# A change to a kernel

A Trainium2 kernel in raw Bass. Each change is traced through the code before it is run; then its result is given, and at the end why.

## The inputs

From the reference program:

~~~python
kernel_name = 'mk_vit_tower_cls_d1_tok_img1024_r4_459782'
~~~

The reference program's inputs, by name, type and shape:

~~~text
x: float32 [16, 96, 96, 3]
cls_tok: float32 [1, 1, 256]
L0_tok_W_proj: float32 [256, 768]
L0_tok_b_proj: float32 [256]
L0_tok_pos_emb: float32 [36, 256]
L0_attn_W_qkv: float32 [256, 768]
L0_attn_b_qkv: float32 [768]
L0_attn_W_out: float32 [256, 256]
L0_attn_b_out: float32 [256]
L0_ffn_w_red: float32 [256, 16]
L0_ffn_wg: float32 [8, 16]
L0_ffn_w1: float32 [8, 256, 1024]
L0_ffn_b1: float32 [8, 1024]
L0_ffn_w2: float32 [8, 1024, 256]
L0_ffn_b2: float32 [8, 256]
~~~

## The kernel

This version passes the check below. Parts that the changes do not touch are left out, as marked.

~~~python
from contextlib import ExitStack
import numpy as np
import concourse.bass as bass
from concourse import mybir
ALU = mybir.AluOpType
ACT = mybir.ActivationFunctionType
F32 = mybir.dt.float32
BF16 = mybir.dt.bfloat16
U32 = mybir.dt.uint32
I32 = mybir.dt.int32
AX = mybir.AxisListType
B, PATCHES, D, HEADS, DH = 16, 36, 256, 16, 16
S = PATCHES + 1
T = B * S
P = 128
NT = -(-T // P)
TP = NT * P
TAIL = T - (NT - 1) * P
PD = 768
KE = PD // P
KD = D // P
HH = HEADS // KD
HS = HH * S
PAIRS = B // 2
ROW_B = 64
ROWS = ROW_B + S
HQ = HEADS // 4
QS = HQ * S
ALLS = HEADS * S
GH = 3
CH = -(-HEADS // GH)
GS = GH * S
VW = DH + 1
VI = HEADS * VW
HALF = T // 2
HALF_T = -(-HALF // P)
E, F = 8, 1024
FT = F // P
OVF = (T + E * (P - 1)) // P - E
RING = 4
FIRST = D + 2 * P
EPS = 1e-5
WARM = 5
NOROW = 1024
APART = 1024
BY_PE = 3
EARLY = 3
ROW = 2 * D + 128
ONCHIP = 2
_F = {}
_at = 0
for _name, _n in (("ident", P), ("kmask", HQ), ("vmask", 2 * HEADS), ("revidx", E), ("revval", NT * E),
                  ("thr", OVF), ("tri", E * E), ("tilenum", OVF), ("tilerow", OVF), ("pow", 2), ("tok", NT), ("norow", 1),
                  ("patch", NT), ("bqk", 2 * D // P), ("bv", D // P), ("boutc", D // P)):
    _F[_name] = (_at, _at + _n)
    _at += _n
NF = _at
_B = {}
_at = 0
for _name, _n in (("seat", ROW_B), ("causal", HS), ("ones", P), ("before", P), ("base", NT * E)):
    _B[_name] = (_at, _at + _n)
    _at += _n
NB = _at
PROJ_AT = {-(-min(P * (j + 1), T) // (2 * S)) - 1 + 3: j for j in range(NT)}
STEPS = max(PROJ_AT) + 1
LAST = PAIRS - 1
SPLIT = ((0, 32), (32, S))
VALUES_AT = (0, 1, 2, 2, 6)
DV = D + E
def constants():
    cf = np.zeros((P, NF), np.float32)
    p = np.arange(P)
    def put(name, v):
        a, b = _F[name]
        cf[:, a:b] = v
    put("ident", np.eye(P))
    put("kmask", p[:, None] // DH % HQ == np.arange(HQ)[None])
    put("vmask", p[:, None] // S == (np.arange(2 * HEADS) % HEADS % GH)[None])
    put("revidx", E - np.arange(E)[None])
    tok = p[:, None] + P * np.arange(NT)[None]
    put("revval", ((tok < T)[:, :, None] * (E - np.arange(E))[None, None]).reshape(P, -1))
    put("thr", P * (1 + np.arange(OVF))[None])
    put("tri", (np.arange(E)[:, None] >= np.arange(E)[None]).reshape(1, -1))
    put("tilenum", np.arange(OVF)[None])
    put("tilerow", APART + P * (1 + np.arange(OVF))[None])
    put("tok", tok)
    put("norow", NOROW)
    put("pow", np.array([[-0.5, 0.5]]))
    put("patch", (tok < T) & (tok % S > 0))
    cb = np.zeros((P, NB), np.float32)
    def putb(name, v):
        a, b = _B[name]
        cb[:, a:b] = v
    row = p[:, None] % ROW_B
    putb("seat", (row < S) & (row == np.arange(ROW_B)[None]))
    causal = np.where((np.arange(S)[None] <= row) | (row >= S), 0.0, -1e30)
    putb("causal", np.tile(causal, (1, HH)))
    putb("ones", 1.0)
    putb("before", p[:, None] < p[None])
    putb("base", np.tile(APART // P * (1 + np.arange(E)), NT)[None])
    slot = np.arange(ONCHIP * P)
    iota = (APART * (1 + slot // P) + slot % P).astype(np.float32).reshape(1, ONCHIP * P)
    return cf, cb.astype(np.dtype("bfloat16")), iota
def vit_tower(nc, embed_in, places_in, b_proj, w_qkv, w_out, w_out_t, b_out, wg, w_red_t, w1, b1, w2, b2,
              cf_d, cb_d, iota_d, out):
    ctx = ExitStack()
    with ctx:
        def sb(name, shape, dt=F32):
            return ctx.enter_context(nc.sbuf_tensor(name, shape, dt))
        def sem(name):
            return ctx.enter_context(nc.semaphore(name))
        slot_d = nc.dram_tensor("slot_scratch", [(E + 1) * APART, ROW], F32, kind="Internal").ap()
        of_expert = slot_d[APART:, :].rearrange("(e a) n -> a e n", a=APART)
        v_d = nc.dram_tensor("v_scratch", [TP, D], F32, kind="Internal").ap()
        cf = sb("cf", [P, NF])
        cb = sb("cb", [P, NB], BF16)
        def C(name):
            a, b = _F[name]
            return cf[:, a:b]
        def CB(name):
            a, b = _B[name]
            return cb[:, a:b]
# ... lines 123 to 136 left out
        wgs = sb("wgs", [E, 16])
        wgsq = sb("wgsq", [E, 16])
        wgn = sb("wgn", [E, 16])
        wgv = sb("wgv", [E, 4])
        wgnt = sb("wgnt", [16, E])
        wredt = sb("wredt", [16, D])
        wmean = sb("wmean", [16, 2])
        woutt = sb("woutt", [P, KD, D])
        Gc = wqkv[:, :, 3 * D:3 * D + E]
        WG = wout[:, :, D:D + E]
# ... lines 147 to 164 left out
        mv = sb("mv", [P, NT, 2])
        veps = sb("veps", [P, NT])
        rstd = sb("rstd", [P, NT])
        stats2 = sb("stats2", [P, NT, 6])
        mv2 = sb("mv2", [P, NT, 2])
        veps2 = sb("veps2", [P, NT])
        rstd2 = sb("rstd2", [P, NT])
        shift2 = sb("shift2", [P, NT])
        hz = sb("hz", [P, NT, ROW])
        nil = sb("nil", [P, ROW])
        xn = hz[:, :, D:2 * D]
        hG = h[:, :, D:D + E]
        one = nc.const_aps.tensor(1.0, (P, 1), BF16)
        hz_id = hz[:, :, :].bitcast(U32)[:, :, 2 * D]
        hz_score = hz[:, :, 2 * D + 1]
        lg = sb("lg", [P, NT, E])
        lmax = sb("lmax", [P, NT])
        prio = sb("prio", [P, NT, E])
        best = sb("best", [P, NT])
        hotb = sb("hotb", [P, NT, E], BF16)
        low = sb("low", [P, NT, E])
        elow = sb("elow", [P, NT, E])
        esum = sb("esum", [P, NT])
        rtmp = sb("rtmp", [P, NT, E])
        key = sb("key", [P, NT])
        keyu = sb("keyu", [P, NT], U32)
        over = sb("over", [P, E, OVF])
        novf = sb("novf", [P, E])
        cnt = sb("cnt", [P, E])
        pre = sb("pre", [P, E, E])
        incl = sb("incl", [P, E])
        excl = sb("excl", [P, E])
        tcmp = sb("tcmp", [P, OVF, E])
        teid = sb("teid", [P, OVF])
        meta = sb("meta", [P, 2 * OVF + 1], I32)
        orow = sb("orow", [P, OVF])
        obase = sb("obase", [P, OVF])
        obefore = sb("obefore", [P, OVF, E])
        spare = sb("spare", [P, 1])
        at = [0]
        def late(n):
            at[0] += n
            return early[:, at[0] - n:at[0]]
        rows = late(RING * ROW).rearrange("p (r n) -> p r n", r=RING)
        more = wide[:, NT * ONCHIP * P:NT * ONCHIP * P + (E - RING) * ROW].rearrange("p (r n) -> p r n", r=E - RING)
        gt = late(2 * FT * P).rearrange("p (b f n) -> p b f n", b=2, f=FT)
        xt = late(2 * KD * P).rearrange("p (b k n) -> p b k n", b=2, k=KD)
        yout = pos[:, 0:2, :]
        hsum = sb("hsum", [P, 2, D])
        def row_of(t):
            r = t % E
            return rows[:, r, :] if r < RING else more[:, r - RING, :]
# ... lines 217 to 221 left out
        ps = ctx.enter_context(nc.psum_tensor("ps", [P, 8, 512], F32))
        BP, BO, BZ = 4, 6, 7
        QK_BANK = ((3, 4, 0, 1), (7, 6, 7, 7))
        BC, BIN, BX = 3, 0, ((6, 5), (BZ, 4))
        PROJ_BANK = (BZ, BZ, BZ, 1, 2)
        cum = ps[:, BC, 0:NT * E]
        cntp = ps[:, BIN, 240:240 + E]
        wg_ps = ps[:, 6, 16:16 + KD * E].rearrange("p (c e) -> p c e", e=E)
        bo_ps = ps[:, 6, 40:40 + E]
        xg = hz[:, :, D:DV]
        def o_bank(u):
            return BO if u < LAST - 1 else LAST - u
        names = """loaded_rest loaded_pos loaded_bproj loaded_iota pos_ready loaded_cf loaded_cb loaded_wqkv loaded_wout
            loaded_bout loaded_b1 loaded_b2 loaded_wg loaded_wred
            embedded h_saved veps_ready rstd_ready xn_ready xnt_ps xnt_ready vrow_ps vrow_ready vrow_stored
            wg_sq wg_norm wgn_ready wgnt_ps wgnt_ready wred_ready g_ps bqs_ready
            qk_ps k0_ready k1_ready q0_ready q1_ready v_zeroed v_ready pads_ready wg_ready
            scores_ps shifted_ready lg_ready probs_ready probst_ps probst_ready o_ps o_ready ot_ps ot_ready
            hb_ready proj_ps veps2_ready rstd2_ready shift2_ready h2_ready z_pool z_act
            loaded_woutt gc_ready wg_ps hg_ready
            hot_ready keyu_ready esum_ready score_ready cum_ps place32_dve
            nil_ready slots_cleared ids_ready spread spill_cleared soon_ps soon0_ready soon1_ready count_ps count_ready hsum_ready
            xt_ps xt_ready hidden_ps gelu_ready y_ps y_ready
            meta_ready
            dve_chain""".split()
        q = {n: sem(n) for n in names}
        loaded_emb = [sem(f"loaded_emb{k}") for k in range(KE)]
        loaded_v = [sem(f"loaded_v{g}") for g in range(2)]
        loaded_w = [sem(f"loaded_w{r}") for r in range(RING)]
        scattered = [sem(f"scattered{b}") for b in range(2)]
        gathered = [sem(f"gathered{t}") for t in range(E)]
        block = ctx.enter_context(nc.Block())
        def tile_of(t):
            b1t = b1s[:, t, :] if t < E else b1o[:, t - E, :]
            b2t = b2s[:, t, :] if t < E else b2o[:, t - E, :]
            return t % RING, b1t, b2t
        @block.sync
        def _(sp):
            sp.dma_start(emb[:, 0, 0:FIRST], embed_in[0][:, 0:FIRST]).then_inc(loaded_emb[0], 16)
            sp.dma_start(emb[:, 0, FIRST:D + TP], embed_in[0][:, FIRST:D + TP]).then_inc(q["loaded_rest"], 16)
            for k in range(1, KE):
                sp.dma_start(emb[:, k, :], embed_in[k]).then_inc(loaded_emb[k], 16)
            sp.dma_start(pos[:, :, :], places_in).then_inc(q["loaded_pos"], 16)
            sp.dma_start(wqkv[:, :, 0:3 * D], w_qkv.rearrange("(k p) n -> p k n", p=P)).then_inc(q["loaded_wqkv"], 16)
# ... lines 266 to 268 left out
            def load_expert(t):
                r = t % RING
                if t >= RING:
                    sp.wait_ge(q["y_ps"], t - RING + 1)
                sp.dma_start(w1s[:, r, :, :], w1[t].rearrange("(k p) f -> p k f", p=P)).then_inc(loaded_w[r], 16)
                sp.dma_start(w2s[:, r, :, :], w2[t].rearrange("(k p) d -> p k d", p=P)).then_inc(loaded_w[r], 16)
            sp.dma_start(bout[:, :], b_out.partition_broadcast(P)).then_inc(q["loaded_bout"], 16)
            sp.wait_ge(q["nil_ready"], 2)
            sp.dma_start(of_expert[0:P, :, :], nil[:, :].unsqueeze(1).to_broadcast([P, E, ROW]))\
              .then_inc(q["slots_cleared"], 16)
            for g, (j0, j1) in enumerate(((0, HALF_T), (HALF_T, NT))):
# ... lines 280 to 292 left out
            for e in range(0, E, 2):
                sp.dma_start(b2s[:, e:e + 2, :], b2[e:e + 2].partition_broadcast(P)).then_inc(q["loaded_b2"], 16)
            sp.wait_ge(q["v_ready"], PAIRS)
            load_expert(RING - 1)
            def load_rows(t):
                sp.dma_start(row_of(t), of_expert[0:P, t, :]).then_inc(gathered[t], 16)
            sp.wait_ge(q["spread"], 16 * NT)
            for t in (*range(ONCHIP, RING), *range(ONCHIP), *range(RING, E)):
                load_rows(t)
# ... lines 302 to 305 left out
            with sp.If(n > 0):
                for t in range(E):
                    sp.wait_ge(gathered[t], 16)
                for i in range(OVF):
                    sp.dma_start(of_expert[(i + 1) * P:(i + 2) * P, :, :], nil[:, :].unsqueeze(1).to_broadcast([P, E, ROW]))\
                      .then_inc(q["spill_cleared"], 16)
                sp.wait_ge(q["spread"], 16 * 2 * NT)
            for i in range(OVF):
                with sp.If(n > i):
                    e = sp.value_load(meta[0:1, i:i + 1], min_val=0, max_val=E - 1)
                    row = sp.value_load(meta[0:1, OVF + i:OVF + i + 1], min_val=0, max_val=(E + 1) * APART - P)
                    r = (E + i) % RING
                    sp.wait_ge(q["y_ps"], E + i - RING + 1)
                    sp.dma_start(w1s[:, r, :, :],
                                 w1[bass.ds(e, 1)].rearrange("o (k p) f -> p (o k) f", p=P)).then_inc(loaded_w[r], 16)
                    sp.dma_start(w2s[:, r, :, :],
                                 w2[bass.ds(e, 1)].rearrange("o (k p) d -> p (o k) d", p=P)).then_inc(loaded_w[r], 16)
                    sp.dma_start(b1o[:, i, :],
                                 b1[:, bass.ds(e, 1), :].rearrange("p o f -> p (o f)")).then_inc(loaded_w[r], 16)
                    sp.dma_start(b2o[:, i, :], b2[bass.ds(e, 1)].partition_broadcast(P).rearrange("p o d -> p (o d)"))\
                      .then_inc(loaded_w[r], 16)
                    sp.wait_ge(scattered[i % 2], 16 * (i // 2 + 1))
                    sp.dma_start(row_of(E + i), slot_d[bass.ds(row, P), :]).then_inc(gathered[i], 16)
            for b in range(2):
                sp.wait_ge(scattered[b], 16 * E // 2)
        @block.scalar
        def _(act):
            act.wait_ge(loaded_emb[0], 16)
            act.dma_start(cf[:, :], cf_d).then_inc(q["loaded_cf"], 16)
            act.dma_start(wgs[:, :], wg).then_inc(q["loaded_wg"], 16)
            act.dma_start(wredt[:, :], w_red_t).then_inc(q["loaded_wred"], 16)
            act.dma_start(bproj[:, :], b_proj).then_inc(q["loaded_bproj"], 16)
            def save_turned(j):
                act.wait_ge(q["xnt_ps"], j + 1)
                nc.scalar.activation(xnt[:, :, j * P:(j + 1) * P],
                                     ps[:, 5 + 2 * (j % 2), 0:KD * P].rearrange("p (k n) -> p k n", k=KD),
                                     ACT.Copy).then_inc(q["xnt_ready"], 1)
            def save_values(j):
                act.wait_ge(q["vrow_ps"], j + 1)
                nc.scalar.activation(hz[:, j, 0:DV], ps[:, VALUES_AT[j], 0:DV], ACT.Copy).then_inc(q["vrow_ready"], 1)
            def second_rows(j):
                act.wait_ge(q["veps2_ready"], j + 1)
                nc.scalar.activation(hz[:, j, 0:D], ps[:, PROJ_BANK[j], 0:D], ACT.Copy)
                act.wait_ge(q["shift2_ready"], j - BY_PE + 1)
                nc.scalar.activation(hz[:, j, D:2 * D], ps[:, PROJ_BANK[j], 0:D], ACT.Identity,
                                     bias=shift2[:, j:j + 1], scale=rstd2[:, j:j + 1]).then_inc(q["z_act"], 1)
            def second_keys(a):
                act.wait_ge(q["qk_ps"], 4 * a + 2)
                for hd in range(HQ):
                    m = nc.scalar.activation(kbd[:, 1, a * B // 2:(a + 1) * B // 2, hd, :],
                                             ps[:, QK_BANK[a][1], 0:HALF].rearrange("p (b s) -> p b s", s=S),
                                             ACT.Identity, bias=bkm[:, hd:hd + 1], scale=C("kmask")[:, hd:hd + 1])
                m.then_inc(q["k1_ready"], 1)
            def second_queries(a):
                act.wait_ge(q["qk_ps"], 4 * a + 4)
                nc.scalar.activation(qt[:, 1, a * HALF:(a + 1) * HALF], ps[:, QK_BANK[a][3], 0:HALF],
                                     ACT.Identity, bias=bqs[:, 1:2], scale=DH ** -0.5).then_inc(q["q1_ready"], 1)
            def exponentials(u):
                act.wait_ge(q["shifted_ready"], u + 1)
                nc.scalar.activation(probs[:, u % 2, 0:ALLS], probs[:, u % 2, 0:ALLS], ACT.Exp).then_inc(q["probs_ready"], 1)
            save_turned(0)
# ... lines 367 to 371 left out
            for j in range(HALF_T, NT):
                save_turned(j)
            act.wait_ge(q["bqs_ready"], 1)
            act.wait_ge(q["pads_ready"], 1)
            second_keys(0)
            second_queries(0)
# ... lines 378 to 380 left out
            second_keys(1)
            act.wait_ge(q["loaded_cf"], 16)
            def save_output(u):
                act.wait_ge(q["ot_ps"], u + 1)
                for c in range(KD):
                    src = ps[:, o_bank(u), VI + c * ROWS:VI + c * ROWS + 2 * ROW_B].rearrange("p (a s) -> p a s", a=2)[:, :, 0:S]
                    nc.scalar.activation(ot[:, c, u * 2 * S:(u + 1) * 2 * S].rearrange("p (a s) -> p a s", a=2),
                                         src, ACT.Identity, bias=bv[:, c:c + 1]).then_inc(q["ot_ready"], 1)
            def save_probs(u):
                if u >= 2:
                    act.wait_ge(q["o_ps"], u - 1)
                for half in range(2):
                    act.wait_ge(q["probst_ps"], 2 * u + half + 1)
                    nc.scalar.activation(probst[:, u % 2, half * GH * ROWS:(half + 1) * GH * ROWS],
                                         ps[0:GS, BP + half, 0:GH * ROWS], ACT.Copy).then_inc(q["probst_ready"], 1)
            def weigh(j):
                act.wait_ge(q["rstd2_ready"], j + 1)
                nc.scalar.activation(elow[:, j, :], low[:, j, :], ACT.Exp, scale=rstd2[:, j:j + 1],
                                     accum_out=esum[:, j:j + 1]).then_inc(q["esum_ready"], 1)
# ... lines 400 to 408 left out
            for u in range(PAIRS - 2, PAIRS):
                save_output(u)
            act.wait_ge(q["hot_ready"], 1)
            for j in range(EARLY):
                weigh(j)
            for j in range(BY_PE, NT):
                second_rows(j)
            for t in range(ONCHIP):
                act.wait_ge(q["soon_ps"], KD * t + 1)
                nc.scalar.activation(xt[:, t, 0, :], ps[:, BX[t][0], 0:P], ACT.Copy).then_inc(q["soon0_ready"], 1)
            act.wait_ge(q["hot_ready"], 2)
            for j in range(EARLY, NT):
                weigh(j)
            nc.scalar.activation(spare[:, :], low[:, 0, 0:1], ACT.Gelu)
            act.wait_ge(q["loaded_b1"], 16)
            def gelu(t):
                b1t = tile_of(t)[1]
                if t >= 2:
                    act.wait_ge(q["y_ps"], t - 1)
                for f in range(FT):
                    if f % 4 == 0:
                        act.wait_ge(q["hidden_ps"], 2 * t + f // 4 + 1)
                    nc.scalar.activation(gt[:, t % 2, f, :],
                                         ps[:, 2 * (t % 2) + f // 4, (f % 4) * P:(f % 4 + 1) * P],
                                         ACT.Gelu, bias=b1t[:, f:f + 1]).then_inc(q["gelu_ready"], 1)
            for t in range(E):
                gelu(t)
            act.wait_ge(q["meta_ready"], 1)
            n = act.value_load(meta[0:1, 2 * OVF:2 * OVF + 1], min_val=0, max_val=OVF)
            for i in range(OVF):
                with act.If(n > i):
                    act.wait_ge(loaded_w[i % RING], 32 * 2 + 64)
                    gelu(E + i)
        @block.tensor
        def _(pe):
            def embed(k, j):
                return nc.tensor.matmul(ps[:, j, 0:D], emb[:, k, D + j * P:D + (j + 1) * P], emb[:, k, 0:D],
                                        start=(k == 0), stop=(k == KE - 1))
            for _ in range(WARM):
                nc.tensor.matmul(ps[:, BZ, :], one.to_broadcast([P, P]), one.to_broadcast([P, 2 * D]), start=True, stop=True)
            for k in range(KE - 3):
                pe.wait_ge(loaded_emb[k], 16)
                for j in range(NT):
                    if k == 0 and j == 2:
                        pe.wait_ge(q["loaded_rest"], 16)
                    embed(k, j)
                if k == 1:
                    pe.wait_ge(q["wgn_ready"], 1)
                    nc.tensor.transpose(ps[0:16, BZ, 0:E], wgn[:, :], ident[0:E, 0:E]).then_inc(q["wgnt_ps"], 1)
                if k == KE - 4:
                    pe.wait_ge(q["wgnt_ready"], 1)
                    pe.wait_ge(q["wred_ready"], 1)
                    for c in range(KD):
                        m = nc.tensor.matmul(ps[:, BZ, 16 + c * E:16 + (c + 1) * E], wredt[:, c * P:(c + 1) * P],
                                             wgnt[:, :], start=True, stop=True)
                    m.then_inc(q["g_ps"], 1)
            for k in range(KE - 3, KE):
                pe.wait_ge(loaded_emb[k], 16)
            for j in range(NT):
                for k in range(KE - 3, KE):
                    m = embed(k, j)
                m.then_inc(q["embedded"], 1)
                if j == NT - 2:
                    pe.wait_ge(q["gc_ready"], 1)
                    pe.wait_ge(q["loaded_woutt"], 16)
                    for c in range(KD):
                        for k in range(KD):
                            nc.tensor.matmul(wg_ps[:, c, :], woutt[:, k, c * P:(c + 1) * P], Gc[:, k, :],
                                             start=(k == 0), stop=(k == KD - 1))
                    pe.wait_ge(q["loaded_cf"], 16)
                    for k in range(KD):
                        m = nc.tensor.matmul(bo_ps, boutc[:, k:k + 1].to_broadcast([P, P]), Gc[:, k, :],
                                             start=(k == 0), stop=(k == KD - 1))
                    m.then_inc(q["wg_ps"], 1)
            def turn_normalised(j):
                pe.wait_ge(q["xn_ready"], j + 1)
                if j >= 2:
                    pe.wait_ge(q["xnt_ready"], j - 1)
                for k in range(KD):
                    m = nc.tensor.transpose(ps[:, 5 + 2 * (j % 2), k * P:(k + 1) * P], xn[:, j, k * P:(k + 1) * P], ident)
                m.then_inc(q["xnt_ps"], 1)
            def value_rows(j):
                pe.wait_ge(q["xnt_ready"], j + 1)
                if j < HALF_T:
                    pe.wait_ge(q["h_saved"], j + 1)
                elif j == HALF_T:
                    pe.wait_ge(q["vrow_ready"], HALF_T)
                else:
                    pe.wait_ge(q["wg_ready"], 1)
                for k in range(KD):
                    m = nc.tensor.matmul(ps[:, VALUES_AT[j], 0:DV], xnt[:, k, j * P:(j + 1) * P],
                                         wqkv[:, k, 2 * D:3 * D + E], start=(k == 0), stop=(k == KD - 1))
                m.then_inc(q["vrow_ps"], 1)
            def keys_or_queries(a, n):
                col = (D, D + P, 0, P)[n]
                for k in range(KD):
                    m = nc.tensor.matmul(ps[:, QK_BANK[a][n], 0:HALF], wqkv[:, k, col:col + P],
                                         xnt[:, k, a * HALF:(a + 1) * HALF], start=(k == 0), stop=(k == KD - 1))
                m.then_inc(q["qk_ps"], 1)
            def scores(u):
                bank = 2 * (u % 2)
# ... lines 510 to 550 left out
            pe.wait_ge(q["loaded_cb"], 16)
            pe.wait_ge(q["pads_ready"], 1)
            scores(0)
            keys_or_queries(1, 0)
            pe.wait_ge(q["vrow_ready"], NT)
            keys_or_queries(1, 1)
            def transposed(u):
                pe.wait_ge(q["probs_ready"], u + 1)
                for half in range(2):
                    if u >= 1:
                        pe.wait_ge(q["probst_ready"], 2 * (u - 1) + half + 1)
                    for g in range(GH):
                        at = (half * GH + g) * GS
                        m = nc.tensor.transpose(ps[0:GS, BP + half, g * ROWS:(g + 1) * ROWS],
                                                probs[:, u % 2, at:at + GS], ident[0:ROWS, 0:ROWS])
                    m.then_inc(q["probst_ps"], 1)
            def attend(u):
                pe.wait_ge(q["v_ready"], u + 1)
                if u == 0:
                    pe.wait_ge(q["k1_ready"], 2)
                elif u < LAST - 1:
                    pe.wait_ge(q["ot_ready"], KD * u)
# ... lines 573 to 582 left out
            def turned(u):
                pe.wait_ge(q["o_ready"], u + 1)
                for c in range(KD):
                    m = nc.tensor.transpose(ps[:, o_bank(u), VI + c * ROWS:VI + (c + 1) * ROWS],
                                            o[:, u % 2, c * P:(c + 1) * P], ident[0:ROWS, 0:ROWS])
                m.then_inc(q["ot_ps"], 1)
            def project(j):
                for k in range(KD):
                    m = nc.tensor.matmul(ps[:, PROJ_BANK[j], 0:DV], ot[:, k, j * P:(j + 1) * P], wout[:, k, :],
                                         start=(k == 0 and j < BY_PE), stop=(k == KD - 1))
                m.then_inc(q["proj_ps"], 1)
            def own_row(j):
                pe.wait_ge(q["hb_ready"], j + 1)
                pe.wait_ge(q["hg_ready"], j + 1)
                nc.tensor.matmul(ps[:, PROJ_BANK[j], 0:DV], ident, h[:, j, :], start=True, stop=False)
            def count_before(j0, j1):
                part = cum[:, j0 * E:j1 * E]
                nc.tensor.matmul(part, CB("ones"), CB("base")[:, j0 * E:j1 * E], start=True, stop=False)
                pe.wait_ge(q["hot_ready"], 1 if j0 == 0 else 2)
                for i in range(j1 - 1):
                    a = max(i + 1, j0)
                    nc.tensor.matmul(cum[:, a * E:j1 * E], CB("ones"),
                                     hotb[:, i, :].unsqueeze(1).to_broadcast([P, j1 - a, E]), start=False, stop=False)
                nc.tensor.matmul(part, CB("before"), hotb[:, j0:j1, :].rearrange("p j e -> p (j e)"),
                                 start=False, stop=True).then_inc(q["cum_ps"], 1)
            def dispatch(j):
                if j < BY_PE:
                    pe.wait_ge(q["z_pool"], j + 1)
                else:
                    pe.wait_ge(q["z_act"], j - BY_PE + 1)
                pe.wait_ge(q["place32_dve"], j + 1)
                for t in range(ONCHIP):
                    for k in range(KD):
                        m = nc.tensor.matmul(ps[:, BX[t][k], 0:P], hz[:, j, D + k * P:D + (k + 1) * P],
                                             place32[:, j, t * P:(t + 1) * P], start=(j == 0), stop=(j == NT - 1))
                        if j == NT - 1:
                            m.then_inc(q["soon_ps"], 1)
            for i in range(1, PAIRS):
# ... lines 621 to 624 left out
                if i == 1:
                    pe.wait_ge(q["k0_ready"], 2)
                    keys_or_queries(1, 2)
                if i >= 2:
                    attend(i - 2)
                if i == 2:
                    pe.wait_ge(q["q0_ready"], 2)
                    keys_or_queries(1, 3)
                if i in PROJ_AT:
                    j = PROJ_AT[i]
                    if j == 0:
                        pe.wait_ge(q["loaded_wout"], 16)
                        pe.wait_ge(q["q1_ready"], 2)
                    else:
                        pe.wait_ge(q["h2_ready"], j)
# ... lines 640 to 668 left out
            def turn_rows(t):
                pe.wait_ge(gathered[t % E], 16 * (t // E + 1))
                if t >= ONCHIP + 2:
                    pe.wait_ge(q["xt_ready"], t - ONCHIP - 1)
                for k in range(KD):
                    m = nc.tensor.transpose(ps[:, 6 + t % 2, k * P:(k + 1) * P],
                                            row_of(t)[:, D + k * P:D + (k + 1) * P], ident)
                m.then_inc(q["xt_ps"], 1)
# ... lines 677 to 694 left out
            def down(t):
                r = t % RING
                if t >= 2:
                    pe.wait_ge(q["y_ready"], t - 1)
                for f in range(FT):
                    if t == 1 and f == FT // 2:
                        turn_rows(2)
                    pe.wait_ge(q["gelu_ready"], FT * t + f + 1)
                    m = nc.tensor.matmul(ps[:, 4 + t % 2, 0:D], gt[:, t % 2, f, :], w2s[:, r, f, :],
                                         start=(f == 0), stop=(f == FT - 1))
                m.then_inc(q["y_ps"], 1)
# ... lines 706 to 720 left out
                with pe.If(n > i):
                    turn_rows(E + i)
                    hidden(E + i)
                    down(E + i)
        @block.vector
        def _(dve):
            chain = [0]
            def link(ins):
                chain[0] += 1
                ins.then_inc(q["dve_chain"], 1)
                dve.wait_ge(q["dve_chain"], chain[0])
            V = nc.vector
            V.memset(nil[:, 0:2 * D], 0.0)
            dve.wait_ge(q["loaded_cf"], 16)
            dve.wait_ge(q["loaded_wg"], 16)
            link(V.tensor_tensor(wgsq[:, :], wgs[:, :], wgs[:, :], ALU.mult))
            V.tensor_reduce(wgv[:, 0:1], wgsq[:, :], AX.X, ALU.add).then_inc(q["wg_sq"], 1)
            dve.wait_ge(q["wg_norm"], 1)
            link(V.tensor_scalar(wgv[:, 2:3], wgv[:, 1:2], 1e-4, None, ALU.max))
            link(V.reciprocal(wgv[:, 3:4], wgv[:, 2:3]))
            V.tensor_scalar(wgn[:, :], wgs[:, :], wgv[:, 3:4], None, ALU.mult).then_inc(q["wgn_ready"], 1)
            def norm_stats(src, st, m, ve, j, signal):
                link(V.bn_stats(st[:, j, :], src))
                link(V.bn_aggr(m[:, j, :], st[:, j, :]))
                V.tensor_scalar(ve[:, j:j + 1], m[:, j, 1:2], EPS, None, ALU.add).then_inc(signal, 1)
            def norm_apply(dst, src, m, rs, j):
                return V.tensor_scalar(dst, src, m[:, j, 0:1], rs[:, j:j + 1], ALU.subtract, ALU.mult)
            V.memset(nil[:, 2 * D + 1:ROW], 0.0).then_inc(q["nil_ready"], 1)
            V.tensor_copy(nil[:, :].bitcast(U32)[:, 2 * D:2 * D + 1], C("norow")).then_inc(q["nil_ready"], 1)
            V.tensor_copy(hz_id, C("tok")).then_inc(q["ids_ready"], 1)
            dve.wait_ge(q["loaded_wred"], 16)
            link(V.tensor_reduce(wmean[:, 0:1], wredt[:, :], AX.X, ALU.add))
            link(V.tensor_scalar(wmean[:, 1:2], wmean[:, 0:1], -1.0 / D, None, ALU.mult))
            V.tensor_scalar(wredt[:, :], wredt[:, :], wmean[:, 1:2], None, ALU.add).then_inc(q["wred_ready"], 1)
            dve.wait_ge(q["wgnt_ps"], 1)
            V.tensor_copy(wgnt[:, :], ps[0:16, BZ, 0:E]).then_inc(q["wgnt_ready"], 1)
            dve.wait_ge(q["g_ps"], 1)
            V.tensor_copy(Gc, ps[:, BZ, 16:16 + KD * E].rearrange("p (k e) -> p k e", e=E)).then_inc(q["gc_ready"], 1)
            V.tensor_scalar(bkm[:, :], C("kmask"), bqk[:, KD + 1:KD + 2], None, ALU.mult)
            V.tensor_scalar(bqs[:, :], bqk[:, 0:KD], DH ** -0.5, None, ALU.mult).then_inc(q["bqs_ready"], 1)
            dve.wait_ge(q["loaded_bproj"], 16)
            dve.wait_ge(q["loaded_pos"], 16)
            for j in range(NT):
                V.scalar_tensor_tensor(pos[:, j, :], bproj[:, :], C("patch")[:, j:j + 1], pos[:, j, :],
                                       ALU.mult, ALU.add).then_inc(q["pos_ready"], 1)
            for j in range(NT + 1):
                if j < NT:
# ... lines 768 to 770 left out
                    dve.wait_ge(q["h_saved"], j + 1)
                    norm_stats(h[:, j, 0:D], stats, mv, veps, j, q["veps_ready"])
                if j:
                    dve.wait_ge(q["rstd_ready"], j)
                    norm_apply(xn[:, j - 1, :], h[:, j - 1, 0:D], mv, rstd, j - 1).then_inc(q["xn_ready"], 1)
            def first_keys(a):
                dve.wait_ge(q["qk_ps"], 4 * a + 1)
                for hd in range(HQ):
                    m = V.tensor_scalar(kbd[:, 0, a * B // 2:(a + 1) * B // 2, hd, :],
                                        ps[:, QK_BANK[a][0], 0:HALF].rearrange("p (b s) -> p b s", s=S),
                                        bqk[:, KD:KD + 1], C("kmask")[:, hd:hd + 1], ALU.add, ALU.mult)
                m.then_inc(q["k0_ready"], 1)
            def first_queries(a):
                dve.wait_ge(q["qk_ps"], 4 * a + 3)
                V.tensor_scalar(qt[:, 0, a * HALF:(a + 1) * HALF], ps[:, QK_BANK[a][2], 0:HALF],
                                DH ** -0.5, bqs[:, 0:1], ALU.mult, ALU.add).then_inc(q["q0_ready"], 1)
            def softmax_top(u):
                s3 = ps[0:ROWS, 2 * (u % 2):2 * (u % 2) + 2, 0:2 * QS].rearrange("p r (h s) -> p r h s", s=S)
                dve.wait_ge(q["scores_ps"], u + 1)
                link(V.tensor_reduce(negmax[:, u % 2, :].rearrange("p (r h) -> p r h", r=2), s3, AX.X, ALU.max, negate=True))
                if u >= 2:
                    dve.wait_ge(q["probst_ps"], 2 * (u - 1))
                V.tensor_tensor(probs[:, u % 2, 0:ALLS].rearrange("p (r h s) -> p r h s", r=2, s=S), s3,
                                negmax[:, u % 2, :].rearrange("p (r h) -> p r h", r=2).unsqueeze(3)
                                .to_broadcast([ROWS, 2, HH, S]), ALU.add).then_inc(q["shifted_ready"], 1)
            def own_logits(j):
                dve.wait_ge(q["proj_ps"], j + 1)
                src = ps[:, PROJ_BANK[j], D:DV]
                if j < BY_PE:
                    dve.wait_ge(q["hg_ready"], j + 1)
                    V.tensor_tensor(lg[:, j, :], src, hG[:, j, :], ALU.add).then_inc(q["lg_ready"], 1)
                else:
                    V.tensor_copy(lg[:, j, :], src).then_inc(q["lg_ready"], 1)
            def second_norm(j):
                dve.wait_ge(q["proj_ps"], j + 1)
                src = ps[:, PROJ_BANK[j], 0:D]
                if j < BY_PE:
                    dve.wait_ge(q["hb_ready"], j + 1)
                    V.tensor_tensor(hz[:, j, 0:D], src, h[:, j, 0:D], ALU.add).then_inc(q["h2_ready"], 1)
                    dve.wait_ge(q["h2_ready"], j + 1)
                    src = hz[:, j, 0:D]
                norm_stats(src, stats2, mv2, veps2, j, q["veps2_ready"])
# ... lines 813 to 825 left out
            def keys(part, j0, j1):
                dve.wait_ge(q["hot_ready"], part + 1)
                dve.wait_ge(q["cum_ps"], part + 1)
                link(V.tensor_tensor(rtmp[:, j0:j1, :], cum[:, j0 * E:j1 * E].rearrange("p (j e) -> p j e", e=E),
                                     hotb[:, j0:j1, :], ALU.mult))
                link(V.tensor_reduce(key[:, j0:j1], rtmp[:, j0:j1, :], AX.X, ALU.add))
            def places(j0, j1):
                for j in range(j0, j1):
                    V.tensor_scalar(place32[:, j, :], iota[:, :], key[:, j:j + 1], None, ALU.is_equal)\
                        .then_inc(q["place32_dve"], 1)
            def scores_of(j0, j1):
                dve.wait_ge(q["esum_ready"], j1)
                V.reciprocal(hz_score[:, j0:j1], esum[:, j0:j1]).then_inc(q["score_ready"], 1)
            def weighted(u):
                o3 = ps[0:ROWS, o_bank(u), 0:VI].rearrange("p (h w) -> p h w", w=VW)
                dve.wait_ge(q["o_ps"], u + 1)
                link(V.reciprocal(rsum[:, u % 2, :], o3[:, :, DH:VW].rearrange("p h w -> p (h w)")))
                if u >= 2:
                    dve.wait_ge(q["ot_ps"], u - 1)
                V.tensor_tensor(o[:, u % 2, :].rearrange("p (h w) -> p h w", w=DH), o3[:, :, 0:DH],
                                rsum[:, u % 2, :].unsqueeze(2).to_broadcast([ROWS, HEADS, DH]), ALU.mult)\
                    .then_inc(q["o_ready"], 1)
            dve.wait_ge(q["wg_ps"], 1)
            V.tensor_copy(WG, wg_ps)
            V.tensor_copy(bo[:, :], bo_ps).then_inc(q["wg_ready"], 1)
            dve.wait_ge(q["bqs_ready"], 1)
            first_keys(0)
            first_queries(0)
# ... lines 854 to 900 left out
                link(V.tensor_tensor(pre[:, :, :], C("tri").rearrange("p (a b) -> p a b", b=E),
                                     novf[:, :].unsqueeze(1).to_broadcast([P, E, E]), ALU.mult))
                link(V.tensor_reduce(incl[:, :], pre[:, :, :], AX.X, ALU.add))
                link(V.tensor_tensor(tcmp[:, :, :], incl[:, :].unsqueeze(1).to_broadcast([P, OVF, E]),
                                     C("tilenum").unsqueeze(2).to_broadcast([P, OVF, E]), ALU.is_le))
# ... lines 906 to 910 left out
                link(V.scalar_tensor_tensor(orow[:, :], teid[:, :], float(APART), C("tilerow"), ALU.mult, ALU.add))
# ... lines 912 to 914 left out
            def rows_turned(t):
                dve.wait_ge(q["xt_ps"], t - ONCHIP + 1)
                dve.wait_ge(q["hidden_ps"], 2 * (t - 1))
                V.tensor_copy(xt[:, t % 2, :, :],
                              ps[:, 6 + t % 2, 0:D].rearrange("p (k n) -> p k n", k=KD))\
                    .then_inc(q["xt_ready"], 1)
            def result(t):
                b2t = tile_of(t)[2]
                score = row_of(t)[:, 2 * D + 1:2 * D + 2]
                dve.wait_ge(gathered[t % E], 16 * (t // E + 1))
                V.scalar_tensor_tensor(hsum[:, t % 2, :], b2t, score, row_of(t)[:, 0:D],
                                       ALU.mult, ALU.add).then_inc(q["hsum_ready"], 1)
                dve.wait_ge(q["hsum_ready"], t + 1)
                dve.wait_ge(q["y_ps"], t + 1)
                if t >= 2:
                    dve.wait_ge(scattered[t % 2], 16 * (t // 2))
                V.scalar_tensor_tensor(yout[:, t % 2, :], ps[:, 4 + t % 2, 0:D], score,
                                       hsum[:, t % 2, :], ALU.mult, ALU.add).then_inc(q["y_ready"], 1)
# ... lines 933 to 943 left out
            dve.wait_ge(q["meta_ready"], 1)
            n = dve.value_load(meta[0:1, 2 * OVF:2 * OVF + 1], min_val=0, max_val=OVF)
            for i in range(OVF):
                with dve.If(n > i):
                    rows_turned(E + i)
                    result(E + i)
        @block.gpsimd
        def _(pool):
            pool.memset(qt[:, :, T:TP], 0.0)
            pool.memset(hz[:, :, 2 * D + 2:ROW], 0.0)
            pool.memset(ot[:, :, T:TP], 0.0)
            pool.memset(probs[:, :, ALLS:CH * GS], 0.0).then_inc(q["pads_ready"], 1)
            pool.memset(vbd[:, :], 0.0).then_inc(q["v_zeroed"], 1)
            pool.wait_ge(q["loaded_cf"], 16)
            pool.wait_ge(q["wg_sq"], 1)
            pool.tensor_tensor(wgv[:, 1:2], wgv[:, 0:1], C("pow")[0:E, 1:2], ALU.pow).then_inc(q["wg_norm"], 1)
            for j in range(NT):
                pool.wait_ge(q["veps_ready"], j + 1)
                pool.tensor_tensor(rstd[:, j:j + 1], veps[:, j:j + 1], C("pow")[:, 0:1], ALU.pow)\
                    .then_inc(q["rstd_ready"], 1)
            pool.wait_ge(q["xn_ready"], NT)
            pool.wait_ge(q["v_zeroed"], 1)
            pool.tensor_copy(
                vbd[:, :].rearrange("p (a h w) -> p a h w", a=PAIRS, w=VW)[:, :, :, DH],
                C("vmask")[0:GS, :].unsqueeze(1).to_broadcast([GS, PAIRS, 2 * HEADS])).then_inc(q["v_zeroed"], 1)
            pool.wait_ge(q["loaded_bout"], 16)
            for j in range(NT):
                pool.wait_ge(q["xn_ready"], j + 1)
                pool.tensor_tensor(h[:, j, 0:D], h[:, j, 0:D], bout[:, :], ALU.add).then_inc(q["hb_ready"], 1)
            pool.wait_ge(q["v_zeroed"], 2)
            for u in range(PAIRS):
                g = u // (PAIRS // 2)
                b0 = 2 * u - g * PAIRS
                pool.wait_ge(loaded_v[g], 16 * GH * len(SPLIT))
                pool.tensor_tensor(
                    vbd[:, 2 * u * VI:2 * (u + 1) * VI].rearrange("p (h w) -> p h w", w=VW)[:, :, 0:DH],
                    v3[g][:, b0:b0 + 2, :].rearrange("p a (h w) -> p (a h) w", w=DH),
                    C("vmask")[0:GS, :].unsqueeze(2).to_broadcast([GS, 2 * HEADS, DH]), ALU.mult).then_inc(q["v_ready"], 1)
            for j in range(NT):
                pool.wait_ge(q["veps2_ready"], j + 1)
                pool.tensor_tensor(rstd2[:, j:j + 1], veps2[:, j:j + 1], C("pow")[:, 0:1], ALU.pow)\
                    .then_inc(q["rstd2_ready"], 1)
                pool.wait_ge(q["rstd2_ready"], j + 1)
                if j < BY_PE:
                    pool.wait_ge(q["h2_ready"], j + 1)
                    pool.tensor_scalar(hz[:, j, D:2 * D], hz[:, j, 0:D], mv2[:, j, 0:1], rstd2[:, j:j + 1],
                                       ALU.subtract, ALU.mult).then_inc(q["z_pool"], 1)
                else:
                    pool.tensor_scalar(shift2[:, j:j + 1], mv2[:, j, 0:1], rstd2[:, j:j + 1], -1.0, ALU.mult, ALU.mult)\
                        .then_inc(q["shift2_ready"], 1)
            def spread(j):
                n = P if j < NT - 1 else TAIL
                pool.indirect_dma_start(slot_d, bass.IndirectOffsetOnAxis(keyu[0:n, j:j + 1], 0), hz[0:n, j, :], None,
                                        bounds_check=(E + 1) * APART - 1, oob_is_err=False).then_inc(q["spread"], 16)
            def scatter(t):
                pool.wait_ge(q["y_ready"], t + 1)
                pool.indirect_dma_start(out, bass.IndirectOffsetOnAxis(row_of(t).bitcast(U32)[:, 2 * D:2 * D + 1], 0), yout[:, t % 2, :], None,
                                        bounds_check=T - 1, oob_is_err=False).then_inc(scattered[t % 2], 16)
            pool.wait_ge(q["ids_ready"], 1)
            pool.wait_ge(q["slots_cleared"], 16)
            pool.wait_ge(q["keyu_ready"], 1)
            for j in range(NT):
                pool.wait_ge(q["score_ready"], 1 if j < EARLY else 2)
                if j >= BY_PE:
                    pool.wait_ge(q["z_act"], j - BY_PE + 1)
                spread(j)
            for t in range(E):
                scatter(t)
            pool.wait_ge(q["meta_ready"], 1)
            n = pool.value_load(meta[0:1, 2 * OVF:2 * OVF + 1], min_val=0, max_val=OVF)
            with pool.If(n > 0):
                pool.wait_ge(q["spill_cleared"], 16 * OVF)
                for j in range(NT):
                    spread(j)
            for i in range(OVF):
                with pool.If(n > i):
                    scatter(E + i)
                    pool.wait_ge(scattered[i % 2], 16 * ((E + i) // 2 + 1))
_OUT = ((B, S, D), "float32")
def kernel(**inputs):
# ... lines 1024 to 1032 left out
    places[:T] = np.tile(rows, (B, 1))
# ... lines 1034 to 1036 left out
    bqkv = a["L0_attn_b_qkv"][order].reshape(3 * KD, P)
    cf, cb, iota = constants()
    for name, v in (("bqk", bqkv[0:2 * KD]), ("bv", bqkv[2 * KD:]), ("boutc", a["L0_attn_b_out"].reshape(KD, P))):
        cf[:, slice(*_F[name])] = v.T
    arrays = {
        "embed_in": emb.reshape(KE, P, TP + D),
        "places": places.reshape(NT, P, D).transpose(1, 0, 2),
        "b_proj": np.tile(a["L0_tok_b_proj"], (P, 1)),
# ... lines 1045 to 1060 left out
    args = [nc.dram_tensor(n, v.shape, mybir.dt.from_np(v.dtype), kind="ExternalInput").ap() for n, v in arrays.items()]
    out = nc.dram_tensor("out", [T, D], F32, kind="ExternalOutput").ap()
# ... lines 1063 to 1066 left out
~~~

## The check

Each version is built for the chip and then run in the instruction-level simulator with its race detector on. The run must end, and the outputs must be finite and agree with the reference within bounds. A version can fail by a data race, a semaphore race, a deadlock, NaN or inf, wrong values, a read of memory that it has not written, or a refusal by the build. The simulator fills memory that was never written with NaN and refuses most reads of bytes that still belong to an earlier tile. The race detector takes semaphore waits and drains, with what follows from them, as order. Queue order serves between TensorE's matmuls and transposes, except in the row-tile case below; on another engine it does not order a compute instruction's write after an earlier compute instruction's read, whatever the distance. It also counts as data races, when nothing orders them, two engines on one PSUM bank and 32-partition quadrant, reads included; two matmuls from different row tiles of one tiling mode into one bank and quadrant; and two Pool instructions in which different Q7 cores both read or both write the same 16 partitions, the cores being counted from each operand's start partition. A wait on an engine's compute instruction covers its earlier compute instructions. Most reads of SBUF or PSUM bytes last written under another tensor's name are refused, padding included.

## Change 1, to the kernel above

~~~diff
--- before.py
+++ after.py
@@ -40,7 +40,7 @@
 RING = 4
 FIRST = D + 2 * P
 EPS = 1e-5
-WARM = 5
+WARM = 4
 NOROW = 1024
 APART = 1024
 BY_PE = 3
@@ -50,7 +50,7 @@
 _F = {}
 _at = 0
 for _name, _n in (("ident", P), ("kmask", HQ), ("vmask", 2 * HEADS), ("revidx", E), ("revval", NT * E),
-                  ("thr", OVF), ("tri", E * E), ("tilenum", OVF), ("tilerow", OVF), ("pow", 2), ("tok", NT), ("norow", 1),
+                  ("thr", OVF), ("tri", E * E), ("tilenum", OVF), ("tilerow", OVF), ("tok", NT), ("norow", 1),
                   ("patch", NT), ("bqk", 2 * D // P), ("bv", D // P), ("boutc", D // P)):
     _F[_name] = (_at, _at + _n)
     _at += _n
@@ -85,7 +85,6 @@
     put("tilerow", APART + P * (1 + np.arange(OVF))[None])
     put("tok", tok)
     put("norow", NOROW)
-    put("pow", np.array([[-0.5, 0.5]]))
     put("patch", (tok < T) & (tok % S > 0))
     cb = np.zeros((P, NB), np.float32)
     def putb(name, v):
@@ -174,7 +173,7 @@
         nil = sb("nil", [P, ROW])
         xn = hz[:, :, D:2 * D]
         hG = h[:, :, D:D + E]
-        one = nc.const_aps.tensor(1.0, (P, 1), BF16)
+        blank = nil[:, 0:D].bitcast(BF16)
         hz_id = hz[:, :, :].bitcast(U32)[:, :, 2 * D]
         hz_score = hz[:, :, 2 * D + 1]
         lg = sb("lg", [P, NT, E])
@@ -201,6 +200,7 @@
         obase = sb("obase", [P, OVF])
         obefore = sb("obefore", [P, OVF, E])
         spare = sb("spare", [P, 1])
+        power = sb("power", [P, 2])
         at = [0]
         def late(n):
             at[0] += n
@@ -234,8 +234,8 @@
         names = """loaded_rest loaded_pos loaded_bproj loaded_iota pos_ready loaded_cf loaded_cb loaded_wqkv loaded_wout
             loaded_bout loaded_b1 loaded_b2 loaded_wg loaded_wred
             embedded h_saved veps_ready rstd_ready xn_ready xnt_ps xnt_ready vrow_ps vrow_ready vrow_stored
-            wg_sq wg_norm wgn_ready wgnt_ps wgnt_ready wred_ready g_ps bqs_ready
-            qk_ps k0_ready k1_ready q0_ready q1_ready v_zeroed v_ready pads_ready wg_ready
+            power_ready wg_sq wg_norm wgn_ready wgnt_ps wgnt_ready wred_ready g_ps bqs_ready
+            qk_ps k0_ready k1_ready q0_ready q1_ready v_zeroed v_ready pads_ready blank_ready wg_ready
             scores_ps shifted_ready lg_ready probs_ready probst_ps probst_ready o_ps o_ready ot_ps ot_ready
             hb_ready proj_ps veps2_ready rstd2_ready shift2_ready h2_ready z_pool z_act
             loaded_woutt gc_ready wg_ps hg_ready
@@ -330,10 +330,11 @@
                 sp.wait_ge(scattered[b], 16 * E // 2)
         @block.scalar
         def _(act):
+            act.dma_start(wgs[:, :], wg).then_inc(q["loaded_wg"], 16)
+            act.dma_start(wredt[:, :], w_red_t).then_inc(q["loaded_wred"], 16)
             act.wait_ge(loaded_emb[0], 16)
             act.dma_start(cf[:, :], cf_d).then_inc(q["loaded_cf"], 16)
-            act.dma_start(wgs[:, :], wg).then_inc(q["loaded_wg"], 16)
-            act.dma_start(wredt[:, :], w_red_t).then_inc(q["loaded_wred"], 16)
+            act.wait_ge(loaded_emb[1], 16)
             act.dma_start(bproj[:, :], b_proj).then_inc(q["loaded_bproj"], 16)
             def save_turned(j):
                 act.wait_ge(q["xnt_ps"], j + 1)
@@ -444,8 +445,9 @@
             def embed(k, j):
                 return nc.tensor.matmul(ps[:, j, 0:D], emb[:, k, D + j * P:D + (j + 1) * P], emb[:, k, 0:D],
                                         start=(k == 0), stop=(k == KE - 1))
+            pe.wait_ge(q["blank_ready"], 1)
             for _ in range(WARM):
-                nc.tensor.matmul(ps[:, BZ, :], one.to_broadcast([P, P]), one.to_broadcast([P, 2 * D]), start=True, stop=True)
+                nc.tensor.matmul(ps[:, BZ, :], blank[:, 0:P], blank, start=True, stop=True)
             for k in range(KE - 3):
                 pe.wait_ge(loaded_emb[k], 16)
                 for j in range(NT):
@@ -730,8 +732,7 @@
                 ins.then_inc(q["dve_chain"], 1)
                 dve.wait_ge(q["dve_chain"], chain[0])
             V = nc.vector
-            V.memset(nil[:, 0:2 * D], 0.0)
-            dve.wait_ge(q["loaded_cf"], 16)
+            V.memset(nil[:, 0:D], 0.0).then_inc(q["blank_ready"], 1)
             dve.wait_ge(q["loaded_wg"], 16)
             link(V.tensor_tensor(wgsq[:, :], wgs[:, :], wgs[:, :], ALU.mult))
             V.tensor_reduce(wgv[:, 0:1], wgsq[:, :], AX.X, ALU.add).then_inc(q["wg_sq"], 1)
@@ -745,13 +746,15 @@
                 V.tensor_scalar(ve[:, j:j + 1], m[:, j, 1:2], EPS, None, ALU.add).then_inc(signal, 1)
             def norm_apply(dst, src, m, rs, j):
                 return V.tensor_scalar(dst, src, m[:, j, 0:1], rs[:, j:j + 1], ALU.subtract, ALU.mult)
-            V.memset(nil[:, 2 * D + 1:ROW], 0.0).then_inc(q["nil_ready"], 1)
-            V.tensor_copy(nil[:, :].bitcast(U32)[:, 2 * D:2 * D + 1], C("norow")).then_inc(q["nil_ready"], 1)
-            V.tensor_copy(hz_id, C("tok")).then_inc(q["ids_ready"], 1)
             dve.wait_ge(q["loaded_wred"], 16)
             link(V.tensor_reduce(wmean[:, 0:1], wredt[:, :], AX.X, ALU.add))
             link(V.tensor_scalar(wmean[:, 1:2], wmean[:, 0:1], -1.0 / D, None, ALU.mult))
             V.tensor_scalar(wredt[:, :], wredt[:, :], wmean[:, 1:2], None, ALU.add).then_inc(q["wred_ready"], 1)
+            V.memset(nil[:, D:2 * D], 0.0)
+            V.memset(nil[:, 2 * D + 1:ROW], 0.0).then_inc(q["nil_ready"], 1)
+            dve.wait_ge(q["loaded_cf"], 16)
+            V.tensor_copy(nil[:, :].bitcast(U32)[:, 2 * D:2 * D + 1], C("norow")).then_inc(q["nil_ready"], 1)
+            V.tensor_copy(hz_id, C("tok")).then_inc(q["ids_ready"], 1)
             dve.wait_ge(q["wgnt_ps"], 1)
             V.tensor_copy(wgnt[:, :], ps[0:16, BZ, 0:E]).then_inc(q["wgnt_ready"], 1)
             dve.wait_ge(q["g_ps"], 1)
@@ -953,13 +956,16 @@
             pool.memset(hz[:, :, 2 * D + 2:ROW], 0.0)
             pool.memset(ot[:, :, T:TP], 0.0)
             pool.memset(probs[:, :, ALLS:CH * GS], 0.0).then_inc(q["pads_ready"], 1)
+            pool.memset(power[:, 0:1], -0.5)
+            pool.memset(power[:, 1:2], 0.5).then_inc(q["power_ready"], 1)
+            pool.wait_ge(q["power_ready"], 1)
+            pool.wait_ge(q["wg_sq"], 1)
+            pool.tensor_tensor(wgv[:, 1:2], wgv[:, 0:1], power[0:E, 1:2], ALU.pow).then_inc(q["wg_norm"], 1)
             pool.memset(vbd[:, :], 0.0).then_inc(q["v_zeroed"], 1)
             pool.wait_ge(q["loaded_cf"], 16)
-            pool.wait_ge(q["wg_sq"], 1)
-            pool.tensor_tensor(wgv[:, 1:2], wgv[:, 0:1], C("pow")[0:E, 1:2], ALU.pow).then_inc(q["wg_norm"], 1)
             for j in range(NT):
                 pool.wait_ge(q["veps_ready"], j + 1)
-                pool.tensor_tensor(rstd[:, j:j + 1], veps[:, j:j + 1], C("pow")[:, 0:1], ALU.pow)\
+                pool.tensor_tensor(rstd[:, j:j + 1], veps[:, j:j + 1], power[:, 0:1], ALU.pow)\
                     .then_inc(q["rstd_ready"], 1)
             pool.wait_ge(q["xn_ready"], NT)
             pool.wait_ge(q["v_zeroed"], 1)
@@ -981,7 +987,7 @@
                     C("vmask")[0:GS, :].unsqueeze(2).to_broadcast([GS, 2 * HEADS, DH]), ALU.mult).then_inc(q["v_ready"], 1)
             for j in range(NT):
                 pool.wait_ge(q["veps2_ready"], j + 1)
-                pool.tensor_tensor(rstd2[:, j:j + 1], veps2[:, j:j + 1], C("pow")[:, 0:1], ALU.pow)\
+                pool.tensor_tensor(rstd2[:, j:j + 1], veps2[:, j:j + 1], power[:, 0:1], ALU.pow)\
                     .then_inc(q["rstd2_ready"], 1)
                 pool.wait_ge(q["rstd2_ready"], j + 1)
                 if j < BY_PE:
@@ -994,11 +1000,13 @@
             def spread(j):
                 n = P if j < NT - 1 else TAIL
                 pool.indirect_dma_start(slot_d, bass.IndirectOffsetOnAxis(keyu[0:n, j:j + 1], 0), hz[0:n, j, :], None,
-                                        bounds_check=(E + 1) * APART - 1, oob_is_err=False).then_inc(q["spread"], 16)
+                                        bounds_check=last_place, oob_is_err=False).then_inc(q["spread"], 16)
             def scatter(t):
                 pool.wait_ge(q["y_ready"], t + 1)
                 pool.indirect_dma_start(out, bass.IndirectOffsetOnAxis(row_of(t).bitcast(U32)[:, 2 * D:2 * D + 1], 0), yout[:, t % 2, :], None,
-                                        bounds_check=T - 1, oob_is_err=False).then_inc(scattered[t % 2], 16)
+                                        bounds_check=last_token, oob_is_err=False).then_inc(scattered[t % 2], 16)
+            last_place = pool.to_reg((E + 1) * APART - 1)
+            last_token = pool.to_reg(T - 1)
             pool.wait_ge(q["ids_ready"], 1)
             pool.wait_ge(q["slots_cleared"], 16)
             pool.wait_ge(q["keyu_ready"], 1)
~~~

### Trace

1. The hunks in the diff's order.
 - `WARM` goes from 5 to 4: the number of warm-up matmuls into bank `BZ` = 7.
 - `pow` (2 columns) leaves `_F` and `constants()`. Later `cf` offsets drop by 2, as does `NF`.
 - `one` goes. `blank = nil[:, 0:D].bitcast(BF16)` comes.
 - New SBUF tensor `power` [128, 2] F32.
 - New semaphores `power_ready`, `blank_ready`.
 - ScalarE queue: the `wgs` and `wredt` loads move ahead of the `loaded_emb[0]` wait and the `cf` load. `bproj` additionally waits for `loaded_emb[1]`.
 - TensorE: waits `blank_ready`, then the warm-up uses `blank`.
 - VectorE: the first memset covers `nil[:, 0:D]` and increments `blank_ready`. The `loaded_cf` wait leaves the front and returns after the `wredt` work, with the other `nil` writes and `hz_id`.
 - Pool: `power` is memset; the `wg_norm` pow moves ahead of the `vbd` memset and of `loaded_cf`; three pow operands change from `C("pow")` to `power`.
 - Pool: the two `bounds_check` values become registers from `pool.to_reg`.

2. Warm-up shapes. `nil[:, 0:D]` is 256 fp32, or 1024 bytes per partition, which is 512 bf16. `blank[:, 0:P]` is a [128, 128] stationary operand and `blank` a [128, 512] moving one; the output `ps[:, BZ, :]` is 512 fp32, one bank. Who writes the bytes? `V.memset(nil[:, 0:D], 0.0).then_inc(q["blank_ready"], 1)`, and `pe.wait_ge(q["blank_ready"], 1)` stands before the loop. No later line rewrites columns 0 to 255 of `nil`. Order and contents both hold.

3. Is `nil` complete before SyncE copies it? The writes are columns 0:256, then 256:512, then 513:640 with `nil_ready` 1, then column 512 with `nil_ready` 2. Both increments come from VectorE, and `sp.wait_ge(q["nil_ready"], 2)` covers the earlier memsets as well. All 640 columns are written.

4. Pool and `power`. Two memsets write columns 0 and 1 on 128 partitions; `power_ready` is on the second. `pool.wait_ge(q["power_ready"], 1)` precedes the first read, `power[0:E, 1:2]`, and covers the earlier memset for column 0. The values -0.5 and 0.5 match the removed table: `rstd` and `rstd2` take column 0, `wg_norm` column 1. Operands are SBUF fp32, legal for Pool.

5. Can the weight-norm chain hang? VectorE waits `loaded_wg`, whose load now has no wait before it. It raises `wg_sq` and waits `wg_norm`; Pool raises that after its memsets and `wg_sq` alone. VectorE then raises `wgn_ready`. `blank_ready` needs nothing. ScalarE's wait for `loaded_emb[1]` is met by SyncE's unconditional load. No cycle appears.

6. What went with the moved `loaded_cf` wait on VectorE? Before the change it stood ahead of `wgsq`, so every VectorE increment after it, `wgn_ready` included, implied that `cf` had landed. Now the steps before `wgn_ready` are: `blank_ready` memset, wait `loaded_wg`, square, reduce, wait `wg_norm`, max, reciprocal, multiply. None waits for `cf`. Pool's contribution, `wg_norm`, also lost that ancestor: `pool.wait_ge(q["loaded_cf"], 16)` now follows the pow.

7. Who relied on it? TensorE at `k == 1` runs `pe.wait_ge(q["wgn_ready"], 1)` and then `nc.tensor.transpose(ps[0:16, BZ, 0:E], wgn[:, :], ident[0:E, 0:E])`. The definition of `ident` is in left-out lines. The printed lines put an identity in `cf`: `("ident", P)` in `_F` and `put("ident", np.eye(P))`. `_B` has no identity entry, no semaphore in `names` stands for one built on chip, and `wgn` is fp32 like `cf`. So the read falls in `cf` columns 0 to 7 of partitions 0 to 7.

8. Does another route order it? TensorE's waits up to that point are `blank_ready` 1, `loaded_emb[0]` 16, `loaded_rest` 16 at `j == 2`, `loaded_emb[1]` 16 and `wgn_ready` 1. ScalarE issues the `cf` load after `loaded_emb[0]`, so that semaphore precedes the write and says nothing of its end. `loaded_rest` and `loaded_emb[1]` belong to SyncE's loads. The Trainium skill's DMA page says that nothing orders DMAs across the engines and that only the full completion increment means the data has landed. The explicit `pe.wait_ge(q["loaded_cf"], 16)` comes at `j == NT - 2`, after the k = 0..2 loop. Nothing orders the `cf` write with this read.

9. Later `ident` reads: `turn_normalised` comes after that explicit wait in TensorE's order. Those close.

10. Other `cf` readers. VectorE: `C("norow")`, `C("tok")`, `bkm`, `bqs` and `C("patch")` all follow the relocated wait. ScalarE: `second_keys` reads `C("kmask")` after `bqs_ready`, which VectorE raises past that wait. Pool: `C("vmask")` follows its own wait. These close.

11. `wredt` no longer waits behind `cf`; it has `dve.wait_ge(q["loaded_wred"], 16)`, and TensorE waits `wred_ready`. `hz_id` is written later, but Pool's spreads wait `ids_ready`. Column 512 of `hz` is disjoint from Pool's pad at 514 and from `xn` at 256:512.

12. The registers: `last_place` = 9215 and `last_token` = 591 are assigned before the first `spread` or `scatter` call, so the closures resolve. The limits are unchanged. Whether the builder accepts a register there, the Trainium skill does not say.

13. Bank 7: the warm-up, transpose and `G` matmuls share TensorE's queue. VectorE reads after `wgnt_ps` and `g_ps`, and TensorE's next write there waits `wgnt_ready`. No conflict.

14. Weighing. The lost order between the `cf` DMA write and the early transpose's read of `ident` exists on every schedule, since it is missing from the waits and not merely tight in time. A read of unwritten NaN bytes is possible only if the load is late. The forecast is a data race on `cf`. The main doubt is the unprinted definition of `ident`.

Verdict before the run: it fails with a data race (chance of passing: 8 in 100).

### Result

The version failed with a data race.

~~~text
RaceCondition: Single-core race (core 0)
READ(cf) without proper synchronization with prior op WRITE(cf) that updates loaded_cf to 16, but this READ only waited on loaded_cf >= 0. The prior op is SDMA packets on HWDGE queue of Activation (qActDynamicHW) engines 0,1,2,3,4,5,6,7,8,9,10,11,12,13,14,15 (#2 on engine 0).
Prior Instruction I-335 : ACT DMACopy wait:S[loaded_emb0]>=16 out=[dt.float32@cf_set:[[307, 128], [1, 307]]] in=[dt.float32@const_f32_set:[[307, 128], [1, 307]]] queue=qActDynamicHW mode=Copy oob_is_err=True cce_op=AluOpType.bypass single_packet=False ant_dge_precooked=True  update:S[loaded_cf]+=16
Current Instruction I-659 :  PE Matmult wait:S[wgn_ready]>=1 out=[dt.float32@ps_set+3584:[[4096, 16], [1, 8]]] in=[dt.float32@cf_set:[[307, 8], [1, 8]], dt.float32@wgn_set:[[16, 8], [1, 16]]] start_tensor_calc=True stop_tensor_calc=True is_transpose=True tile_size=(32, 32) tile_position=(0, 0)  update:S[wgnt_ps]++1
~~~

## Trying a fix

Steps 6 to 8 found this fault. I-335 is ScalarE's `cf` load, raising `loaded_cf` to 16; I-659 is the `k == 1` transpose, reading `cf` columns 0 to 7 with only `wgn_ready` awaited. TensorE needs its own `loaded_cf` wait there.

~~~diff
--- before.py
+++ after.py
@@ -456,4 +456,5 @@
                     embed(k, j)
                 if k == 1:
+                    pe.wait_ge(q["loaded_cf"], 16)
                     pe.wait_ge(q["wgn_ready"], 1)
                     nc.tensor.transpose(ps[0:16, BZ, 0:E], wgn[:, :], ident[0:E, 0:E]).then_inc(q["wgnt_ps"], 1)
~~~

The full count of 16 orders the whole `cf` write before the transpose and every later TensorE read. The load waits only for `loaded_emb[0]`, so the new wait closes no cycle, and no other DMA increments `loaded_cf`. VectorE, ScalarE and Pool readers in the printed lines have their order. What remains is a fault hidden behind this one: the `pool.to_reg` bounds or a `cf` reader in a left-out line. Both look unlikely. Chance of passing: 90 in 100.

The patched version passed the check.

The run confirms that the added wait cures the fault: TensorE now has the full `loaded_cf` count before the transpose; the patched version was not run on a chip. The transpose and the `k` = 2 embeddings behind it now wait for all of `cf`. "TensorE needs its own `loaded_cf` wait there" is too strong: VectorE could instead wait for `loaded_cf` before writing `wgn`.

## Why change 1 failed

The rule is in the Trainium skill's DMA page: only the full completion increment shows that the data has landed. Before the change, VectorE's early `loaded_cf` wait protected the read, because VectorE raised `wgn_ready` only after it.

By that rule a chip could read stale identity values and so spoil `wgnt`, `Gc` and the routing; how often was not measured.

The trace in hindsight. Steps 6 to 8 decided it, and they hold. Step 7 rested on the left-out definition of `ident`, inferred from `("ident", P)` in `_F`; the message settles it by naming `cf_set`. Recounted: 512 bf16 in `blank`, 640 columns in `nil`, limits 9215 and 591. The builder's acceptance of registers in step 12 is settled too, since a program reached the simulator and the patched version passed with them.

To carry over. When a wait is moved later on one engine or on several, list every semaphore that each such engine raises between the old and new place, and check each reader or later writer of the DMA's buffer, on that engine or another, whose order after the DMA came only from the moved waits, whether directly, through one of those semaphores or through a chain of them.
